# A change to a kernel

A Trainium2 kernel in Tile for eight cores. Each change is traced through the code before it is run; then its result is given, and at the end why.

## The inputs

From the reference program:

~~~python
kernel_name = 'mk_flamingo_gated_d1_seqx_r2_4d1db9'
~~~

The reference program's inputs, by name, type and shape, before any split over the cores:

~~~text
x: bfloat16 [8, 512, 512]
ctx_1024: bfloat16 [8, 512, 512]
g_xattn: bfloat16 [1]
g_ffn: bfloat16 [1]
L0_xattn_Wq: bfloat16 [512, 512]
L0_xattn_bq: bfloat16 [512]
L0_xattn_Wk: bfloat16 [512, 512]
L0_xattn_bk: bfloat16 [512]
L0_xattn_Wv: bfloat16 [512, 512]
L0_xattn_bv: bfloat16 [512]
L0_xattn_Wo: bfloat16 [512, 512]
L0_xattn_bo: bfloat16 [512]
L0_ffn_Wr: bfloat16 [512, 8]
L0_ffn_br: bfloat16 [8]
L0_ffn_W1: bfloat16 [8, 512, 2048]
L0_ffn_b1: bfloat16 [8, 2048]
L0_ffn_W2: bfloat16 [8, 2048, 512]
L0_ffn_b2: bfloat16 [8, 512]
~~~

## The kernel

This version passes the check below. Parts that the changes do not touch are left out, as marked.

~~~python
import math
import numpy as np
import concourse.bass as bass
from concourse import mybir
from concourse.masks import make_identity
from concourse.libnrt import ArmIdentity, PhysicalAddress, get_dma_mask_from_physical
F32 = mybir.dt.float32
BF = mybir.dt.bfloat16
U32 = mybir.dt.uint32
I32 = mybir.dt.int32
ACT = mybir.ActivationFunctionType
ALU = mybir.AluOpType
AX = mybir.AxisListType
GROUPS = [list(range(8))]
ARMS = 512
CAP = 615
SLOTS = 640
NKEY = 32
KBITS = (5, 10, 15, 20, 24)
ROUNDS = len(KBITS)
BIG = 1.0e6
SAFE = 60.0 * 60.0 * 32.0
def input_shard_spec():
    s = ("core_a", "core_b", "hbm")
    return {
        "x": (s, None, None),
        "ctx_1024": (s, None, None),
        "L0_ffn_W1": (s, None, None),
        "L0_ffn_b1": (s, None),
        "L0_ffn_W2": (s, None, None),
        "L0_ffn_b2": (s, None),
    }
# ... lines 33 to 35 left out
    at = 0
    def add(name, a):
        nonlocal at
        a = np.asarray(a, np.float32)
        if a.ndim == 1:
            a = np.broadcast_to(a[None, :], (128, a.shape[0]))
        parts.append(a)
        cols[name] = (at, at + a.shape[1])
        at += a.shape[1]
# ... lines 45 to 56 left out
def kernel(tc, ins, outs):
    nc = tc.nc
    V, S, G, T = nc.vector, nc.scalar, nc.gpsimd, nc.tensor
# ... lines 60 to 63 left out
    with contextlib.ExitStack() as es:
        sb = es.enter_context(tc.sbuf_pool(name="sb", bufs=1))
        wk = es.enter_context(tc.sbuf_pool(name="wk", bufs=3))
        dr = es.enter_context(tc.tile_pool(name="dr", bufs=1, space=bass.MemoryType.DRAM))
        pa_cm = tc.sbuf_pool(name="pa", bufs=1)
        pa = pa_cm.__enter__()
        pa_cm2 = tc.sbuf_pool(name="wkP", bufs=12)
        wkP = pa_cm2.__enter__()
        psS = es.enter_context(tc.psum_pool(name="psS", bufs=2))
        psO = es.enter_context(tc.psum_pool(name="psO", bufs=2))
        psG = es.enter_context(tc.psum_pool(name="psG", bufs=2))
        pid = nc.sync.partition_id()
        es.enter_context(tc.manual_schedule())
        x_sb = pa.tile([128, 4, 512], BF, name="x_sb")
        xv = ins["x"][0].rearrange("(t p) d -> p t d", p=128)
        wT = {nm: pa.tile([128, 4, 512], BF, name="T_" + nm) for nm in ("Wk", "ctx", "Wq", "Wv", "Wo")}
        src = {"Wk": ins["L0_xattn_Wk"][:, :], "ctx": ins["ctx_1024"][0], "Wq": ins["L0_xattn_Wq"][:, :],
               "Wv": ins["L0_xattn_Wv"][:, :], "Wo": ins["L0_xattn_Wo"][:, :]}
        def load_T(nm, lo=0, hi=512):
            nc.sync.dma_start_transpose(out=wT[nm][:, :, lo:hi], in_=src[nm][lo:hi, :])
        brow = sb.tile([24, 128], BF, name="brow")
        g2 = sb.tile([128, 2], BF, name="g2")
        bv_b = pa.tile([128, 512], BF, name="bv_b")
        bo_b = pa.tile([128, 512], BF, name="bo_b")
        br_b = sb.tile([128, 8], BF, name="br_b")
        wr = sb.tile([128, 4, 8], BF, name="wr")
        b2r = sb.tile([128, 512], BF, name="b2r")
        wsink2 = sb.tile([128, 8], F32, name="wsink2")
        ct = sb.tile([128, ctab.shape[1]], F32, name="ct")
        w1 = sb.tile([128, 4, 2048], BF, name="w1")
        w2 = sb.tile([128, 16, 512], BF, name="w2")
# ... lines 95 to 114 left out
        def C(name):
            a, b = ccol[name]
            return ct[:, a:b]
        ones_bf = sb.tile([128, 128], BF, name="ones_bf")
        V.memset(ones_bf[:], 1.0)
        warm = pa.tile([128, 512], BF, name="warm")
        V.memset(warm[:], 0.0)
        nhalf = sb.tile([128, 8], F32, name="nhalf")
        G.memset(nhalf[:], -0.5)
        ident = sb.tile([128, 128], BF, name="ident")
        make_identity(nc, ident[:])
        identf = pa.tile([128, 128], F32, name="identf")
        G.tensor_copy(identf[:], ident[:])
        ej = pa.tile([128, 4, 32], BF, name="ej")
# ... lines 129 to 131 left out
        tg = sb.tile([128, 2], F32, name="tg")
        S.activation(tg[:], nhalf[:, 0:2], ACT.Tanh)
        pw = psO.tile([128, 512], F32, name="po")
        def spin(n):
            for i in range(n):
                T.matmul(pw[:], lhsT=ones_bf[:], rhs=warm[:], start=True, stop=True)
        spin(12)
        bias = sb.tile([128, 24], F32, name="bias")
        pb = psG.tile([128, 4, 128], BF, name="pg")
        T.transpose(pb[:, 0, 0:24], brow[:], ident[0:24, 0:24])
        S.copy(bias[:], pb[:, 0, 0:24])
        def transpose4(src_, dst, cp):
            pt = psG.tile([128, 4, 128], BF, name="pg")
            for dc in range(4):
                T.transpose(pt[:, dc, :], src_[:, dc * 128:(dc + 1) * 128], ident[:])
            cp(dst, pt[:])
        def ln_stats(src_):
            st = wk.tile([128, 6], F32, name="st")
            mv = wk.tile([128, 4], F32, name="mv")
            V.bn_stats(st[:], src_)
            V.bn_aggr(mv[:, 0:2], st[:])
            V.tensor_scalar(out=mv[:, 2:3], in0=mv[:, 1:2], scalar1=1e-5, scalar2=None, op0=ALU.add)
            G.tensor_tensor(out=mv[:, 3:4], in0=mv[:, 2:3], in1=nhalf[:, 0:1], op=ALU.pow)
            return mv
        def ln_apply(src_, dst, mv):
            V.tensor_scalar(out=dst, in0=src_, scalar1=mv[:, 0:1], scalar2=mv[:, 3:4], op0=ALU.subtract, op1=ALU.mult)
        xn = pa.tile([128, 4, 512], BF, name="xn")
        xnT = pa.tile([128, 4, 512], BF, name="xnT")
        QT = pa.tile([128, 4, 512], BF, name="QT")
        KT = pa.tile([128, 4, 512], BF, name="KT")
        Vt = pa.tile([128, 4, 512], BF, name="Vt")
        sqK = pa.tile([128, 4, 512], BF, name="sqK")
        sqQ = pa.tile([128, 4, 512], BF, name="sqQ")
        xb = pa.tile([128, 4, 512], F32, name="xb")
        tbo = pa.tile([128, 512], F32, name="tbo")
        OT = pa.tile([128, 4, 512], BF, name="OT")
        x2 = sb.tile([128, 4, 512], F32, name="x2")
        xn2 = sb.tile([128, 4, 512], BF, name="xn2")
        logits = sb.tile([128, 4, 8], F32, name="logits")
        gsend = sb.tile([128, 8, 4], F32, name="gsend")
        oh1 = sb.tile([128, 4, 8], F32, name="oh1")
        oh2 = sb.tile([128, 4, 8], F32, name="oh2")
        ppool = pa
        scale = 1.0 / math.sqrt(32.0)
        def proj_T(dst, w, rhs, j, bcol, eng, lo=0, hi=512):
            pq = psG.tile([128, 512], F32, name="pg")
            for dc in range(4):
                T.matmul(pq[:, 0:hi - lo], lhsT=w[:, dc, j * 128:(j + 1) * 128], rhs=rhs[:, dc, lo:hi], start=(dc == 0), stop=(dc == 3))
            if eng == "act":
                S.activation(dst[:, j, lo:hi], pq[:, 0:hi - lo], ACT.Identity, bias=bias[:, bcol:bcol + 1], scale=1.0)
            else:
                V.tensor_scalar(out=dst[:, j, lo:hi], in0=pq[:, 0:hi - lo], scalar1=bias[:, bcol:bcol + 1], scalar2=None, op0=ALU.add)
        def K(j, eng="dve"):
            proj_T(KT, wT["Wk"], wT["ctx"], j, 4 + j, eng)
            G.tensor_tensor(out=sqK[:, j], in0=KT[:, j], in1=KT[:, j], op=ALU.mult)
        def Q(j, qc, eng="dve"):
            proj_T(QT, wT["Wq"], xnT, j, j, eng, qc * 256, qc * 256 + 256)
            if qc == 1:
                G.tensor_tensor(out=sqQ[:, j], in0=QT[:, j], in1=QT[:, j], op=ALU.mult)
        def proj_V(kt):
            pv_ = psG.tile([128, 512], F32, name="pg")
            for dc in range(4):
                T.matmul(pv_[:], lhsT=wT["ctx"][:, dc, kt * 128:(kt + 1) * 128], rhs=wT["Wv"][:, dc, :], start=(dc == 0), stop=(dc == 3))
            V.tensor_tensor(out=Vt[:, kt, :], in0=pv_[:], in1=bv_b[:], op=ALU.add)
        units = [(qc, j, kh, pr) for qc in range(2) for j in range(4) for kh in range(2) for pr in range(2)]
        def scores(u):
            qc, j, kh, pr = u
            ps = psS.tile([128, 2, 512], F32, name="ps")
            for kl in range(2):
                kt = kh * 2 + kl
                for i in range(2):
                    r = 32 * (2 * pr + i)
                    T.matmul(ps[:, i, kl * 256:(kl + 1) * 256], lhsT=KT[r:r + 32, j, kt * 128:(kt + 1) * 128],
                             rhs=QT[r:r + 32, j, qc * 256:(qc + 1) * 256], start=True, stop=True, tile_position=(r, 0))
            return ps
        def expo(ps):
            P = wkP.tile([128, 2, 512], BF, name="P")
            S.activation(P[:], ps[:], ACT.Exp, scale=scale)
            return P
        os_t = {}
        Ou = pa.tile([128, 4, 256], F32, name="Ou")
        Ssb = pa.tile([128, 256], F32, name="Ssb")
        Rq = pa.tile([128, 2, 4, 4], F32, name="Rq")
        Rw = pa.tile([128, 2, 4, 4, 32], F32, name="Rw")
        def pv(qc, j, kh, Ps):
            if kh == 0 and j == 0 and qc == 0:
                os_t[1] = psO.tile([128, 2, 256], F32, name="po")
            if kh == 0 and (j % 2 == 0 or qc == 1):
                os_t[0] = psO.tile([128, 2, 256], F32, name="po")
            os_ = os_t[0]
            sm_ = os_t[1][:, 0, :] if qc == 0 else os_[:, 1, :]
            o_ = os_[:, j % 2, :] if qc == 0 else os_[:, 0, :]
            for kl in range(2):
                kt = kh * 2 + kl
                first = kt == 0
                last = kt == 3
                for h in range(4):
                    T.matmul(o_[32 * h:32 * h + 32, :], lhsT=Vt[:, kt, (4 * j + h) * 32:(4 * j + h + 1) * 32],
                             rhs=Ps[h // 2][:, h % 2, kl * 256:(kl + 1) * 256],
                             start=(first and (j % 2 == 0 or qc == 1)), stop=last, tile_position=(0, 32 * h), skip_group_check=True)
                for h in range(4):
                    T.matmul(sm_[32 * h:32 * h + 32, :], lhsT=(ej[:, j, :] if qc == 0 else ones_bf[:, 0:32]),
                             rhs=Ps[h // 2][:, h % 2, kl * 256:(kl + 1) * 256],
                             start=(first and j == 0 and qc == 0), stop=(last and (j == 3 or qc == 1)), tile_position=(0, 32 * h), skip_group_check=True)
            if kh == 1 and qc == 0:
                V.tensor_copy(Ou[:, j, :], o_)
                if j == 3:
                    V.tensor_copy(Ssb[:], sm_)
            if kh == 1 and qc == 1:
                rc = wk.tile([128, 256], F32, name="rc")
                for c0, c1 in (((0, 256),) if j < 3 else ((0, 128), (128, 256))):
                    V.reciprocal(rc[:, c0:c1], sm_[:, c0:c1])
                    V.tensor_tensor(out=OT[:, j, 256 + c0:256 + c1], in0=o_[:, c0:c1], in1=rc[:, c0:c1], op=ALU.mult)
        def norm_T(qc, big):
            pt = psG.tile([128, 2, 128], F32, name="pg")
            for t in range(2):
                T.transpose(pt[:, t, :], Ssb[:, t * 128:(t + 1) * 128], identf[:])
            V.reciprocal(Rq[:].rearrange("p t j h -> p t h j"), pt[:].rearrange("p t (h c) -> p t h c", c=32)[:, :, :, 0:4])
            big(Rw[:, 0], Rq[:, 0].unsqueeze(3).to_broadcast([128, 4, 4, 32]))
            big(Rw[:, 1], Rq[:, 1].unsqueeze(3).to_broadcast([128, 4, 4, 32]))
        def norm_R(qc, j0):
            pr_ = psG.tile([128, 2, 256], F32, name="pg")
            for jj in range(2):
                for t in range(2):
                    T.matmul(pr_[:, jj, t * 128:(t + 1) * 128], lhsT=Rw[:, t, j0 + jj].rearrange("p h c -> p (h c)"), rhs=identf[:],
                             start=True, stop=True)
            V.tensor_tensor(out=OT[:, j0:j0 + 2, qc * 256:(qc + 1) * 256], in0=pr_[:], in1=Ou[:, j0:j0 + 2, :], op=ALU.mult)
        tails = {}
        def tail_A(tt):
            py = psG.tile([128, 512], F32, name="pg")
            for j in range(4):
                T.matmul(py[:], lhsT=OT[:, j, tt * 128:(tt + 1) * 128], rhs=wT["Wo"][:, j, :], start=(j == 0), stop=(j == 3))
            V.scalar_tensor_tensor(out=x2[:, tt], in0=py[:], scalar=tg[:, 0:1], in1=xb[:, tt], op0=ALU.mult, op1=ALU.add)
            tails[tt] = ln_stats(x2[:, tt])
        def tail_N(tt):
            ln_apply(x2[:, tt], xn2[:, tt], tails[tt])
        def tail_B(tt, cp):
            xT = wk.tile([128, 4, 128], BF, name="xT")
            transpose4(xn2[:, tt], xT[:], cp)
            tails[tt] = xT
        def tail_C(tt):
            xT = tails[tt]
            pl = psG.tile([128, 8], F32, name="pg")
            for dc in range(4):
                T.matmul(pl[:], lhsT=xT[:, dc, :], rhs=wr[:, dc, :], start=(dc == 0), stop=(dc == 3))
            V.tensor_tensor(out=logits[:, tt, :], in0=pl[:], in1=br_b[:], op=ALU.add)
        def gate(t0, t1):
            n = t1 - t0
            srt = wk.tile([128, 4, 8], F32, name="srt")
            ids = wk.tile([128, 4, 8], U32, name="ids")
            idf = wk.tile([128, 4, 8], F32, name="idf")
            ex = wk.tile([128, 4, 8], F32, name="ex")
            sm = wk.tile([128, 4], F32, name="sm")
            for tt in range(t0, t1):
                V.max(out=srt[:, tt, :], in_=logits[:, tt, :])
            V.tensor_tensor(out=ex[:, t0:t1], in0=logits[:, t0:t1], in1=srt[:, t0:t1, 0:1].to_broadcast([128, n, 8]), op=ALU.subtract)
            S.activation(ex[:, t0:t1], ex[:, t0:t1], ACT.Exp)
            for tt in range(t0, t1):
                V.max_index(out=ids[:, tt, :], in_max=srt[:, tt, :], in_values=logits[:, tt, :])
            V.tensor_copy(idf[:, t0:t1], ids[:, t0:t1])
            i8 = C("iota8").unsqueeze(1).to_broadcast([128, n, 8])
            V.tensor_tensor(out=oh1[:, t0:t1], in0=i8, in1=idf[:, t0:t1, 0:1].to_broadcast([128, n, 8]), op=ALU.is_equal)
            V.tensor_tensor(out=oh2[:, t0:t1], in0=i8, in1=idf[:, t0:t1, 1:2].to_broadcast([128, n, 8]), op=ALU.is_equal)
            V.reduce_sum(out=sm[:, t0:t1], in_=ex[:, t0:t1], axis=AX.X)
            V.reciprocal(sm[:, t0:t1], sm[:, t0:t1])
            msk = wk.tile([128, 4, 8], F32, name="msk")
            V.tensor_tensor(out=msk[:, t0:t1], in0=oh1[:, t0:t1], in1=oh2[:, t0:t1], op=ALU.add)
            V.tensor_tensor(out=ex[:, t0:t1], in0=ex[:, t0:t1], in1=sm[:, t0:t1].unsqueeze(2).to_broadcast([128, n, 8]), op=ALU.mult)
            V.tensor_tensor(out=gsend[:].rearrange("p e t -> p t e")[:, t0:t1], in0=ex[:, t0:t1], in1=msk[:, t0:t1], op=ALU.mult)
        qk = sb.tile([128, 4], F32, name="qk")
        flag = sb.tile([1, 1], I32, name="flag")
        blk = pa.tile([128, 32], BF, name="blk")
        okh = pa.tile([128, 1], BF, name="okh")
        def bound(sq, col):
            pg_ = psG.tile([128, 512], F32, name="pg")
            for j in range(4):
                T.matmul(pg_[32 * j:32 * j + 32, :], lhsT=blk[:], rhs=sq[:, j, :], start=True, stop=True, tile_position=(0, 32 * j), skip_group_check=True)
            V.reduce_max(out=qk[:, col:col + 1], in_=pg_[:], axis=AX.X)
        def bound_ok():
            V.tensor_tensor(out=qk[:, 2:3], in0=qk[:, 0:1], in1=qk[:, 1:2], op=ALU.mult)
            V.tensor_scalar(out=okh[:], in0=qk[:, 2:3], scalar1=SAFE, scalar2=None, op0=ALU.is_le)
        def bound_flag():
            pf = psG.tile([128, 8], F32, name="pg")
            T.matmul(pf[0:1, 0:1], lhsT=okh[:], rhs=ones_bf[:, 0:1], start=True, stop=True)
            V.tensor_copy(flag[:], pf[0:1, 0:1])
        def ln1(tt):
            mv = ln_stats(x_sb[:, tt])
            return mv
        def ln1_apply(tt, mv, cp):
            ln_apply(x_sb[:, tt], xn[:, tt], mv)
            transpose4(xn[:, tt], xnT[:, :, tt * 128:(tt + 1) * 128], cp)
        mvs = {}
        for tt in range(2):
            mvs[tt] = ln1(tt)
        for tt in range(2):
            ln_apply(x_sb[:, tt], xn[:, tt], mvs[tt])
        K(0, "act")
        K(1, "dve")
        transpose4(xn[:, 0], xnT[:, :, 0:128], V.tensor_copy)
        transpose4(xn[:, 1], xnT[:, :, 128:256], V.tensor_copy)
        Q(0, 0, "dve")
        wsink = pa.tile([128, 8], F32, name="wsink")
        def base():
            S.activation(tg[:], g2[:], ACT.Tanh)
            G.tensor_copy(blk[:], C("blk"))
            G.tensor_scalar(out=tbo[:], in0=bo_b[:], scalar1=tg[:, 0:1], scalar2=None, op0=ALU.mult)
            for tt in range(4):
                G.tensor_tensor(out=xb[:, tt], in0=tbo[:], in1=x_sb[:, tt], op=ALU.add)
        def xT(tt):
            transpose4(xn[:, tt], xnT[:, :, tt * 128:(tt + 1) * 128], V.tensor_copy)
        bg = {
            0: [lambda: K(2), lambda: V.tensor_copy(wsink[:], pw[:, 0:8])],
            1: [lambda: proj_V(0)],
            2: [lambda: Q(1, 0)],
            3: [lambda: proj_V(1)],
            4: [lambda: proj_V(2), lambda: mvs.update({2: ln1(2)})],
            5: [lambda: proj_V(3), lambda: mvs.update({3: ln1(3)})],
            6: [lambda: Q(2, 0), lambda: [ln_apply(x_sb[:, t], xn[:, t], mvs[t]) for t in (2, 3)], lambda: base()],
            7: [lambda: K(3)],
            8: [lambda: xT(2)],
            9: [lambda: Q(3, 0)],
            10: [lambda: xT(3)],
            11: [lambda: Q(0, 1)],
            12: [lambda: Q(1, 1)],
            13: [lambda: Q(2, 1)],
            14: [lambda: Q(3, 1)],
            15: [lambda: bound(sqK, 0)],
            17: [lambda: norm_T(0, G.tensor_copy)],
            18: [lambda: bound(sqQ, 1)],
            19: [lambda: norm_R(0, 0), bound_ok],
            20: [lambda: norm_R(0, 2)],
            22: [lambda: tail_A(0)],
            23: [lambda: tail_N(0), bound_flag],
            24: [lambda: tail_A(1)],
            25: [lambda: tail_N(1)],
            26: [lambda: tail_B(0, V.tensor_copy)],
            28: [lambda: tail_C(0), lambda: tail_B(1, V.tensor_copy)],
            30: [lambda: tail_C(1)],
            31: [lambda: gate(0, 2)],
        }
        pvs = {4: [0], 6: [1], 8: [2], 9: [3], 10: [4], 12: [5]}
        for m in range(6, 16):
# ... lines 374 to 376 left out
        for n in range(32):
            nxt = scores(units[n + 1]) if n + 1 < 32 else None
            Ps[n] = expo(cur)
            cur = nxt
            for m in pvs.get(n, []):
                qc, j, kh, pr = units[2 * m]
                pv(qc, j, kh, (Ps[2 * m], Ps[2 * m + 1]))
# ... lines 384 to 386 left out
        def exact_attention():
            with tc.For_i(0, 4, 1) as qt, tc.For_i(0, 4, 1) as j:
                qs = wk.tile([128, 1, 128], BF, name="qs_")
                ks = wk.tile([128, 1, 512], BF, name="ks_")
                vs = wk.tile([128, 4, 128], BF, name="vs_")
                ot = wk.tile([128, 1, 128], BF, name="ot_")
                V.tensor_copy(qs[:], QT[:, bass.ds(j, 1), bass.ds(qt * 128, 128)])
                V.tensor_copy(ks[:], KT[:, bass.ds(j, 1), :])
                V.tensor_copy(vs[:], Vt[:, :, bass.ds(j * 128, 128)])
                for i in range(4):
                    r = 32 * i
                    ps = psS.tile([128, 2, 512], F32, name="ps")
                    T.matmul(ps[:, 0, :], lhsT=qs[r:r + 32, 0, :], rhs=ks[r:r + 32, 0, :], start=True, stop=True, tile_position=(r, 0))
                    mx = wk.tile([128, 4], F32, name="mx")
                    V.reduce_max(out=mx[:, 0:1], in_=ps[:, 0, :], axis=AX.X)
                    V.tensor_scalar(out=mx[:, 1:2], in0=mx[:, 0:1], scalar1=-scale, scalar2=None, op0=ALU.mult)
                    Pf = wk.tile([128, 512], F32, name="Pf")
                    S.activation(Pf[:], ps[:, 0, :], ACT.Exp, bias=mx[:, 1:2], scale=scale, accum_out=mx[:, 2:3])
                    V.reciprocal(mx[:, 3:4], mx[:, 2:3])
                    Pn = wk.tile([128, 512], BF, name="Pn")
                    V.tensor_scalar(out=Pn[:], in0=Pf[:], scalar1=mx[:, 3:4], scalar2=None, op0=ALU.mult)
                    PT = wk.tile([128, 4, 128], BF, name="PT")
                    transpose4(Pn[:], PT[:], V.tensor_copy)
                    po = psO.tile([128, 2, 256], F32, name="po")
                    for kt in range(4):
                        T.matmul(po[r:r + 32, 0, 0:128], lhsT=vs[:, kt, r:r + 32], rhs=PT[:, kt, :],
                                 start=(kt == 0), stop=(kt == 3), tile_position=(0, r), skip_group_check=True)
                    V.tensor_copy(ot[r:r + 32, 0, :], po[r:r + 32, 0, 0:128])
                V.tensor_copy(OT[:, bass.ds(j, 1), bass.ds(qt * 128, 128)], ot[:])
            for tt in range(2):
                tail_A(tt)
                tail_N(tt)
                tail_B(tt, V.tensor_copy)
                tail_C(tt)
            gate(0, 2)
        safe = nc.values_load(flag[0:1, 0:1], min_val=0, max_val=128)
        with tc.If(safe < 128):
            exact_attention()
        tail_A(2)
        tail_N(2)
        tail_A(3)
        tail_B(2, S.copy)
        tail_N(3)
        tail_C(2)
        tail_B(3, S.copy)
        tail_C(3)
        gate(2, 4)
        pa_cm2.__exit__(None, None, None)
        pa_cm.__exit__(None, None, None)
        pb_ = es.enter_context(tc.sbuf_pool(name="pb", bufs=1, reuse_waits="tile"))
        xall = dr.tile([4, 8, 128, 512], BF, name="xall")
        R = sb.tile([128, 8, 4], F32, name="R")
        with tc.collective(replica_groups=GROUPS, shared_outs=[xall[:], R[:]], sems=5) as cc:
            cc.remote_dma_broadcast_einops(R[:], gsend[:], remote_sem=cc.sems[4], rearrange="R p S f -> S p R f")
            for tt in range(4):
                cc.remote_dma_broadcast_einops(xall[tt], xn2[:, tt, :], remote_sem=cc.sems[tt], repeat="R p f -> S R p f")
            cc.wait_inc(cc.sems[4], 16, acquire=[R[:]])
            for tt in range(4):
                cc.wait_inc(cc.sems[tt], 16, acquire=[xall[tt]])
        Rf = R[:].rearrange("p b t -> p (b t)")
        tab = sb.tile([128, 66], F32, name="tab")
        G.tensor_copy(tab[:, 64:65], C("pcol"))
        G.tensor_copy(tab[:, 32:64], Rf)
        zero32 = sb.tile([128, 32], F32, name="zero32")
        G.memset(zero32[:], 0.0)
        pw2 = psO.tile([128, 512], F32, name="po")
        def spin2(n):
            for i in range(n):
                T.matmul(pw2[:], lhsT=ones_bf[:], rhs=w1[:, 0, 0:512], start=True, stop=True)
        lo = sb.tile([128, 1], F32, name="lo")
        V.memset(lo[:], 1e-30)
        W = [2.0 ** -b for b in KBITS]
        thr = wk.tile([128, NKEY], F32, name="thr")
        V.tensor_scalar(out=thr[:], in0=C("kp1"), scalar1=W[0], scalar2=None, op0=ALU.mult)
        spin2(4)
        for r in range(ROUNDS):
            nk = NKEY if r < ROUNDS - 1 else NKEY // 2
            cmp = wk.tile([128, 32, NKEY], BF, name="cmp")
            V.tensor_tensor(out=cmp[:, :, 0:nk], in0=Rf.unsqueeze(2).to_broadcast([128, 32, nk]),
                            in1=thr[:, 0:nk].unsqueeze(1).to_broadcast([128, 32, nk]), op=ALU.is_ge)
            pc = psG.tile([128, 4, NKEY], F32, name="pg")
# ... lines 468 to 473 left out
            if r + 1 < ROUNDS:
                bthr = wk.tile([128, NKEY], F32, name="bthr")
                V.tensor_scalar(out=bthr[:], in0=C("kp1"), scalar1=W[r + 1], scalar2=lo[:], op0=ALU.mult, op1=ALU.add)
            cnt = wk.tile([128, NKEY], F32, name="cnt")
            V.reduce_sum(out=cnt[:, 0:nk], in_=pc[:, :, 0:nk].rearrange("p a k -> p k a"), axis=AX.X)
            sel = wk.tile([128, NKEY], F32, name="sel")
            nsel = wk.tile([128, 1], F32, name="nsel")
            V.tensor_scalar(out=sel[:, 0:nk], in0=cnt[:, 0:nk], scalar1=float(CAP) - 0.5, scalar2=None, op0=ALU.is_ge, op1=ALU.add, accum_out=nsel[:])
            if r + 1 < ROUNDS:
                thr = wk.tile([128, NKEY], F32, name="thr")
                V.scalar_tensor_tensor(out=thr[:], in0=nsel[:].to_broadcast([128, NKEY]), scalar=W[r], in1=bthr[:], op0=ALU.mult, op1=ALU.add)
        V.scalar_tensor_tensor(out=lo[:], in0=nsel[:], scalar=W[-1], in1=lo[:], op0=ALU.mult, op1=ALU.add)
        mask = sb.tile([128, 32], F32, name="mask")
        V.tensor_scalar(out=mask[:], in0=Rf, scalar1=lo[:], scalar2=None, op0=ALU.is_ge)
        cs = sb.tile([128, 32], F32, name="cs")
        V.tensor_tensor_scan(out=cs[:], data0=mask[:], data1=zero32[:], initial=0.0, op0=ALU.add, op1=ALU.add)
        pbase = psG.tile([128, 8], F32, name="pg")
        T.matmul(pbase[:, 0:1], lhsT=C("tri"), rhs=cs[:, 31:32], start=True, stop=True)
        spin2(3)
        be = sb.tile([128, 2], F32, name="be")
        V.tensor_copy(be[:, 0:1], pbase[:, 0:1])
        V.tensor_tensor(out=be[:, 1:2], in0=pbase[:, 0:1], in1=cs[:, 31:32], op=ALU.add)
        V.scalar_tensor_tensor(out=tab[:, 0:32], in0=cs[:], scalar=be[:, 0:1], in1=mask[:], op0=ALU.add, op1=ALU.mult)
        oh_a = sb.tile([128, SLOTS], F32, name="oh_a")
        OH = sb.tile([128, SLOTS], F32, name="OH")
        er = sb.tile([128, 5, 32], F32, name="er")
        gt = sb.tile([128, 5, 32], F32, name="gt")
        tgs = sb.tile([128, 5, 32], F32, name="tgs")
        rowf = sb.tile([128, 5], F32, name="rowf")
        gs = sb.tile([128, 5], F32, name="gs")
        rowi = sb.tile([128, 5], I32, name="rowi")
        xg = pb_.tile([128, 5, 512], BF, name="xg")
        xrows = xall[:].rearrange("t b p d -> (t b p) d")
        SL = ((0, 2), (2, 5))
        pts = []
        def onehot(c0, c1):
            V.tensor_scalar(out=oh_a[:, c0 * 128:c1 * 128], in0=C("iota")[:, c0 * 128:c1 * 128], scalar1=be[:, 0:1], scalar2=None, op0=ALU.is_ge)
            V.scalar_tensor_tensor(out=OH[:, c0 * 128:c1 * 128], in0=C("iota")[:, c0 * 128:c1 * 128], scalar=be[:, 1:2],
                                   in1=oh_a[:, c0 * 128:c1 * 128], op0=ALU.is_lt, op1=ALU.mult)
            pt = psG.tile([128, 3, 66], F32, name="pg")
            for c in range(c0, c1):
                T.matmul(pt[:, c - c0, 0:65], lhsT=OH[:, c * 128:(c + 1) * 128], rhs=tab[:, 0:65], start=True, stop=True)
            pts.append(pt)
        def rows(k):
            (c0, c1), pt = SL[k], pts[k]
            for c in range(c0, c1):
                V.scalar_tensor_tensor(out=er[:, c], in0=pt[:, c - c0, 0:32], scalar=C("slot1")[:, c:c + 1], in1=C("frow"),
                                       op0=ALU.is_equal, op1=ALU.mult, accum_out=rowf[:, c:c + 1])
            V.tensor_tensor(out=rowi[:, c0:c1], in0=rowf[:, c0:c1], in1=pt[:, 0:c1 - c0, 64], op=ALU.add)
            for c in range(c0, c1):
                G.indirect_dma_start(out=xg[:, c, :], out_offset=None, in_=xrows,
                                     in_offset=bass.IndirectOffsetOnAxis(ap=rowi[:, c:c + 1].bitcast(U32), axis=0))
        def gates(k):
            (c0, c1), pt = SL[k], pts[k]
            V.tensor_copy(tgs[:, c0:c1], pt[:, 0:c1 - c0, 32:64])
            for c in range(c0, c1):
                V.scalar_tensor_tensor(out=gt[:, c], in0=pt[:, c - c0, 0:32], scalar=C("slot1")[:, c:c + 1], in1=tgs[:, c],
                                       op0=ALU.is_equal, op1=ALU.mult, accum_out=gs[:, c:c + 1])
        onehot(0, 2)
        spin2(6)
        rows(0)
        onehot(2, 5)
        spin2(8)
        rows(1)
        gates(0)
        gates(1)
        V.tensor_scalar(out=gs[:], in0=gs[:], scalar1=tg[:, 1:2], scalar2=None, op0=ALU.mult)
        slot = sb.tile([128, 32], F32, name="slot")
        V.tensor_scalar(out=slot[:], in0=cs[:], scalar1=be[:, 0:1], scalar2=-1.0, op0=ALU.add, op1=ALU.add)
        ok = sb.tile([128, 32], F32, name="ok")
        V.scalar_tensor_tensor(out=ok[:], in0=slot[:], scalar=float(CAP) - 0.5, in1=mask[:], op0=ALU.is_lt, op1=ALU.mult)
        ssend = sb.tile([128, 8, 4], F32, name="ssend")
        ssf = ssend[:].rearrange("p b t -> p (b t)")
        V.scalar_tensor_tensor(out=ssf, in0=slot[:], scalar=-BIG, in1=ok[:], op0=ALU.add, op1=ALU.mult)
        V.tensor_scalar(out=ssf, in0=ssf, scalar1=BIG, scalar2=None, op0=ALU.add)
        b2g = pb_.tile([128, 5, 512], F32, name="b2g")
        Q = sb.tile([128, 8, 4], F32, name="Q")
        with tc.collective(replica_groups=GROUPS, shared_outs=[Q[:]], sems=1) as cc:
            cc.remote_dma_broadcast_einops(Q[:], ssend[:], remote_sem=cc.sems[0], rearrange="R p S f -> S p R f")
            cc.wait_inc(cc.sems[0], 16, acquire=[Q[:]])
        for c in range(5):
            G.tensor_scalar(out=b2g[:, c], in0=b2r[:], scalar1=gs[:, c:c + 1], scalar2=None, op0=ALU.mult)
        S.copy(wsink2[:], pw2[:, 0:8])
        xgT = pb_.tile([128, 4, SLOTS], BF, name="xgT")
        hT = pb_.tile([128, 16, SLOTS], BF, name="hT")
        def mm1(lo_, hi_):
            n_ = hi_ - lo_
            for hh in range(16):
                ph = psS.tile([128, 2, 512], F32, name="ps")
                for dc in range(4):
                    T.matmul(ph[:, 0, 0:n_], lhsT=w1[:, dc, hh * 128:(hh + 1) * 128], rhs=xgT[:, dc, lo_:hi_],
                             start=(dc == 0), stop=(dc == 3))
                S.activation(hT[:, hh, lo_:hi_], ph[:, 0, 0:n_], ACT.Silu, bias=bias[:, 8 + hh:9 + hh], scale=1.0)
        for c in range(2):
            transpose4(xg[:, c, :], xgT[:, :, c * 128:(c + 1) * 128], V.tensor_copy)
        mm1(0, 256)
        for c in range(2, 5):
            transpose4(xg[:, c, :], xgT[:, :, c * 128:(c + 1) * 128], V.tensor_copy)
        mm1(256, CAP)
        ybuf = [dr.tile([8, SLOTS, 256], BF, name="ybuf%d" % h) for h in range(2)]
        qo = sb.tile([128, 8, 4], F32, name="qo")
        V.tensor_tensor(out=qo[:], in0=Q[:], in1=C("eoff").unsqueeze(2).to_broadcast([128, 8, 4]), op=ALU.add)
        yi = sb.tile([128, 2, 4], I32, name="yi")
        for k, oh in enumerate((oh1, oh2)):
            qm = wk.tile([128, 4, 8], F32, name="qm")
            V.tensor_tensor(out=qm[:], in0=qo[:].rearrange("p e t -> p t e"), in1=oh[:], op=ALU.mult)
            qs = wk.tile([128, 4], F32, name="qs")
            V.reduce_sum(out=qs[:], in_=qm[:], axis=AX.X)
            V.tensor_copy(yi[:, k, :], qs[:])
        yg = [pb_.tile([128, 2, 4, 256], BF, name="yg%d" % h) for h in range(2)]
        fall = [pb_.tile([128, 4, 8, 256], BF, name="fall%d" % h) for h in range(2)]
        fin = [pb_.tile([128, 4, 256], BF, name="fin%d" % h) for h in range(2)]
# ... lines 586 to 588 left out
        ylast = [pb_.tile([128, 256], BF, name="ylast%d" % h) for h in range(2)]
        for h in range(2):
            G.memset(ylast[h][:], 0.0)
        def mm2(h, c):
            m = min(128, CAP - c * 128)
            py = psO.tile([128, 512], F32, name="po")
            for hh in range(16):
                T.matmul(py[0:m, 0:256], lhsT=hT[:, hh, c * 128:c * 128 + m], rhs=w2[:, hh, h * 256:(h + 1) * 256], start=(hh == 0), stop=(hh == 15))
            yo = ylast[h] if m < 128 else wk.tile([128, 256], BF, name="yo")
            V.scalar_tensor_tensor(out=yo[0:m, :], in0=py[0:m, 0:256], scalar=gs[0:m, c:c + 1], in1=b2g[0:m, c, h * 256:(h + 1) * 256],
                                   op0=ALU.mult, op1=ALU.add)
            return yo
        def chip(arm):
            lo = int(arm) - int(arm) % 8
            by_rank = {}
            for k in range(lo, lo + 8):
                by_rank[ArmIdentity(k, n=ARMS).logical % 8] = k % 128
            return by_rank
        def bcast(cc, sem, h, c, yo):
            cc.remote_dma_broadcast_einops(ybuf[h][:, c * 128:(c + 1) * 128, :], yo[:], remote_sem=sem, repeat="R p f -> S R p f")
        with tc.collective(replica_groups=GROUPS, shared_outs=[ybuf[0][:]], sems=1) as cc:
            for c in range(5):
                bcast(cc, cc.sems[0], 0, c, mm2(0, c))
            cc.wait_inc(cc.sems[0], 80, acquire=[ybuf[0][:]])
        with tc.collective(replica_groups=GROUPS, shared_outs=[ybuf[1][:], fall[0][:], fall[1][:]], sems=6) as cc:
            def gather(h, tt):
                yrows = ybuf[h][:].rearrange("e s d -> (e s) d")
                for k in range(2):
                    G.indirect_dma_start(out=yg[h][:, k, tt, :], out_offset=None, in_=yrows,
                                         in_offset=bass.IndirectOffsetOnAxis(ap=yi[:, k, tt:tt + 1].bitcast(U32), axis=0),
                                         oob_is_err=False)
            def combine(h, tt):
                t1 = wk.tile([128, 256], F32, name="t1")
                V.tensor_tensor(out=t1[:], in0=x2[:, tt, h * 256:(h + 1) * 256], in1=yg[h][:, 0, tt, :], op=ALU.add)
                V.tensor_tensor(out=fin[h][:, tt], in0=t1[:], in1=yg[h][:, 1, tt, :], op=ALU.add)
            def send(h, tts, sem):
                for arm in tc.SwitchCoreId([mybir.EngineType.Pool], n=ARMS):
                    rank, ids = arm.logical % 8, chip(arm)
                    if rank:
                        to = PhysicalAddress.from_phys(ids[0], node_id=arm.node_id_4)
                        for tt in tts:
                            cc.remote_dma(fall[h][:, tt, rank, :], fin[h][:, tt, :], remote_sem=cc.sems[sem], pid=to.pnc, routing_id=to.rid,
                                          dma_engine_mask=get_dma_mask_from_physical(int(arm) % 128, ids[0]))
                    else:
                        n = len(tts) * sum(get_dma_mask_from_physical(ids[r], ids[0]).bit_count() for r in range(1, 8))
                        cc.wait_inc(cc.sems[sem], n, acquire=[fall[h][:, tts[0]:tts[-1] + 1]])
            for c in range(4):
                bcast(cc, cc.sems[0], 1, c, mm2(1, c))
                gather(0, c)
            for tt in range(2):
                combine(0, tt)
            send(0, [0, 1], 1)
            bcast(cc, cc.sems[0], 1, 4, mm2(1, 4))
            cc.wait_inc(cc.sems[0], 80, acquire=[ybuf[1][:]])
            for tt in range(2, 4):
                combine(0, tt)
            send(0, [2, 3], 2)
            gather(1, 0)
            gather(1, 1)
            combine(1, 0)
            combine(1, 1)
            gather(1, 2)
            send(1, [0, 1], 3)
            gather(1, 3)
            combine(1, 2)
            combine(1, 3)
            send(1, [2], 4)
            send(1, [3], 5)
        ov = out.rearrange("b (t p) (h d) -> p t b h d", p=128, h=2)
        with tc.If(pid == 0):
            for h in range(2):
                for tt in range(4):
                    nc.sync.dma_start(out=ov[:, tt, 0, h, :], in_=fin[h][:, tt])
                    nc.sync.dma_start(out=ov[:, tt, 1:8, h, :], in_=fall[h][:, tt, 1:8])
~~~

## The check

Each version is built for the chip and then run in the instruction-level simulator with its race detector on. The run must end, and the outputs must be finite and agree with the reference within bounds. A version can fail by a data race, a semaphore race, a deadlock, NaN or inf, wrong values, a read of memory that it has not written, or a refusal by the build. The simulator fills memory that was never written with NaN and refuses most reads of bytes that still belong to an earlier tile. Tile gives a tile its slot at its first write; tiles of one tag take their slots in the order in which the code first writes them, while other ready work may be reordered; a deadlock over slots is found when the kernel is built. The race detector takes semaphore waits and drains, with what follows from them, as order. Queue order serves between TensorE's matmuls and transposes, except in the row-tile case below; on another engine it does not order a compute instruction's write after an earlier compute instruction's read, whatever the distance. It also counts as data races, when nothing orders them, two engines on one PSUM bank and 32-partition quadrant, reads included; two matmuls from different row tiles of one tiling mode into one bank and quadrant; and two Pool instructions in which different Q7 cores both read or both write the same 16 partitions, the cores being counted from each operand's start partition. A wait on an engine's compute instruction covers its earlier compute instructions. Most reads of SBUF or PSUM bytes last written under another tensor's name are refused, padding included.

## Change 1, to the kernel above

~~~diff
--- before.py
+++ after.py
@@ -162,8 +162,10 @@
         Vt = pa.tile([128, 4, 512], BF, name="Vt")
         sqK = pa.tile([128, 4, 512], BF, name="sqK")
         sqQ = pa.tile([128, 4, 512], BF, name="sqQ")
-        xb = pa.tile([128, 4, 512], F32, name="xb")
         tbo = pa.tile([128, 512], F32, name="tbo")
+        tboh = pa.tile([128, 512], BF, name="tboh")
+        tb2 = pa.tile([64, 512], BF, name="tb2")
+        G.memset(tb2[:], 0.0)
         OT = pa.tile([128, 4, 512], BF, name="OT")
         x2 = sb.tile([128, 4, 512], F32, name="x2")
         xn2 = sb.tile([128, 4, 512], BF, name="xn2")
@@ -214,13 +216,13 @@
         Rq = pa.tile([128, 2, 4, 4], F32, name="Rq")
         Rw = pa.tile([128, 2, 4, 4, 32], F32, name="Rw")
         def pv(qc, j, kh, Ps):
-            if kh == 0 and j == 0 and qc == 0:
+            direct = qc == 1 and j == 3
+            if kh == 0 and j == 0:
                 os_t[1] = psO.tile([128, 2, 256], F32, name="po")
-            if kh == 0 and (j % 2 == 0 or qc == 1):
+            if kh == 0 and j % 2 == 0:
                 os_t[0] = psO.tile([128, 2, 256], F32, name="po")
-            os_ = os_t[0]
-            sm_ = os_t[1][:, 0, :] if qc == 0 else os_[:, 1, :]
-            o_ = os_[:, j % 2, :] if qc == 0 else os_[:, 0, :]
+            sm_ = os_t[1][:, 1 if direct else 0, :]
+            o_ = os_t[0][:, j % 2, :]
             for kl in range(2):
                 kt = kh * 2 + kl
                 first = kt == 0
@@ -228,43 +230,57 @@
                 for h in range(4):
                     T.matmul(o_[32 * h:32 * h + 32, :], lhsT=Vt[:, kt, (4 * j + h) * 32:(4 * j + h + 1) * 32],
                              rhs=Ps[h // 2][:, h % 2, kl * 256:(kl + 1) * 256],
-                             start=(first and (j % 2 == 0 or qc == 1)), stop=last, tile_position=(0, 32 * h), skip_group_check=True)
+                             start=(first and j % 2 == 0), stop=last, tile_position=(0, 32 * h), skip_group_check=True)
                 for h in range(4):
-                    T.matmul(sm_[32 * h:32 * h + 32, :], lhsT=(ej[:, j, :] if qc == 0 else ones_bf[:, 0:32]),
+                    T.matmul(sm_[32 * h:32 * h + 32, :], lhsT=(ones_bf[:, 0:32] if direct else ej[:, j, :]),
                              rhs=Ps[h // 2][:, h % 2, kl * 256:(kl + 1) * 256],
-                             start=(first and j == 0 and qc == 0), stop=(last and (j == 3 or qc == 1)), tile_position=(0, 32 * h), skip_group_check=True)
-            if kh == 1 and qc == 0:
+                             start=(first and j == 0), stop=(last and (j == 3 or (qc == 1 and j == 2))), tile_position=(0, 32 * h), skip_group_check=True)
+            if kh == 1 and not direct:
                 V.tensor_copy(Ou[:, j, :], o_)
-                if j == 3:
+                if j == (2 if qc else 3):
                     V.tensor_copy(Ssb[:], sm_)
-            if kh == 1 and qc == 1:
+            if kh == 1 and direct:
                 rc = wk.tile([128, 256], F32, name="rc")
-                for c0, c1 in (((0, 256),) if j < 3 else ((0, 128), (128, 256))):
+                for c0, c1 in ((0, 128), (128, 256)):
                     V.reciprocal(rc[:, c0:c1], sm_[:, c0:c1])
-                    V.tensor_tensor(out=OT[:, j, 256 + c0:256 + c1], in0=o_[:, c0:c1], in1=rc[:, c0:c1], op=ALU.mult)
+                    V.scalar_tensor_tensor(out=OT[:, j, 256 + c0:256 + c1], in0=o_[:, c0:c1], scalar=tg[:, 0:1], in1=rc[:, c0:c1], op0=ALU.mult, op1=ALU.mult)
         def norm_T(qc, big):
             pt = psG.tile([128, 2, 128], F32, name="pg")
             for t in range(2):
                 T.transpose(pt[:, t, :], Ssb[:, t * 128:(t + 1) * 128], identf[:])
-            V.reciprocal(Rq[:].rearrange("p t j h -> p t h j"), pt[:].rearrange("p t (h c) -> p t h c", c=32)[:, :, :, 0:4])
-            big(Rw[:, 0], Rq[:, 0].unsqueeze(3).to_broadcast([128, 4, 4, 32]))
-            big(Rw[:, 1], Rq[:, 1].unsqueeze(3).to_broadcast([128, 4, 4, 32]))
-        def norm_R(qc, j0):
+            n = 3 if qc else 4
+            V.reciprocal(Rq[:, :, 0:n].rearrange("p t j h -> p t h j"), pt[:].rearrange("p t (h c) -> p t h c", c=32)[:, :, :, 0:n])
+            V.tensor_scalar(out=Rq[:, :, 0:n], in0=Rq[:, :, 0:n], scalar1=tg[:, 0:1], scalar2=None, op0=ALU.mult)
+            for t in range(2):
+                big(Rw[:, t, 0:n], Rq[:, t, 0:n].unsqueeze(3).to_broadcast([128, n, 4, 32]))
+        def norm_R(qc, j0, nj=2):
             pr_ = psG.tile([128, 2, 256], F32, name="pg")
-            for jj in range(2):
+            for jj in range(nj):
                 for t in range(2):
                     T.matmul(pr_[:, jj, t * 128:(t + 1) * 128], lhsT=Rw[:, t, j0 + jj].rearrange("p h c -> p (h c)"), rhs=identf[:],
                              start=True, stop=True)
-            V.tensor_tensor(out=OT[:, j0:j0 + 2, qc * 256:(qc + 1) * 256], in0=pr_[:], in1=Ou[:, j0:j0 + 2, :], op=ALU.mult)
+            V.tensor_tensor(out=OT[:, j0:j0 + nj, qc * 256:(qc + 1) * 256], in0=pr_[:, 0:nj], in1=Ou[:, j0:j0 + nj, :], op=ALU.mult)
         tails = {}
+        def tail_P(tt):
+            py = psG.tile([128, 512], F32, name="pg")
+            T.matmul(py[:], lhsT=ident[:], rhs=x_sb[:, tt], start=True, stop=False)
+            T.matmul(py[:], lhsT=ones_bf[0:64, :], rhs=tb2[:], start=False, stop=False)
+            tails[tt] = py
         def tail_A(tt):
-            py = psG.tile([128, 512], F32, name="pg")
+            py = tails[tt]
             for j in range(4):
-                T.matmul(py[:], lhsT=OT[:, j, tt * 128:(tt + 1) * 128], rhs=wT["Wo"][:, j, :], start=(j == 0), stop=(j == 3))
-            V.scalar_tensor_tensor(out=x2[:, tt], in0=py[:], scalar=tg[:, 0:1], in1=xb[:, tt], op0=ALU.mult, op1=ALU.add)
-            tails[tt] = ln_stats(x2[:, tt])
-        def tail_N(tt):
-            ln_apply(x2[:, tt], xn2[:, tt], tails[tt])
+                T.matmul(py[:], lhsT=OT[:, j, tt * 128:(tt + 1) * 128], rhs=wT["Wo"][:, j, :], start=False, stop=(j == 3))
+            mv = ln_stats(py[:])
+            S.copy(x2[:, tt], py[:])
+            tails[tt] = mv
+        def tail_N(tt, eng="dve"):
+            mv = tails[tt]
+            if eng == "act":
+                nm = wk.tile([128, 1], F32, name="nm")
+                V.scalar_tensor_tensor(out=nm[:], in0=mv[:, 0:1], scalar=-1.0, in1=mv[:, 3:4], op0=ALU.mult, op1=ALU.mult)
+                S.activation(xn2[:, tt], x2[:, tt], ACT.Identity, bias=nm[:], scale=mv[:, 3:4])
+            else:
+                ln_apply(x2[:, tt], xn2[:, tt], mv)
         def tail_B(tt, cp):
             xT = wk.tile([128, 4, 128], BF, name="xT")
             transpose4(xn2[:, tt], xT[:], cp)
@@ -335,8 +351,9 @@
             S.activation(tg[:], g2[:], ACT.Tanh)
             G.tensor_copy(blk[:], C("blk"))
             G.tensor_scalar(out=tbo[:], in0=bo_b[:], scalar1=tg[:, 0:1], scalar2=None, op0=ALU.mult)
-            for tt in range(4):
-                G.tensor_tensor(out=xb[:, tt], in0=tbo[:], in1=x_sb[:, tt], op=ALU.add)
+            G.tensor_copy(tboh[:], tbo[:])
+            G.tensor_copy(tb2[0:1, :], tbo[0:1, :])
+            G.tensor_tensor(out=tb2[32:33, :], in0=tbo[32:33, :], in1=tboh[32:33, :], op=ALU.subtract)
         def xT(tt):
             transpose4(xn[:, tt], xnT[:, :, tt * 128:(tt + 1) * 128], V.tensor_copy)
         bg = {
@@ -360,14 +377,17 @@
             18: [lambda: bound(sqQ, 1)],
             19: [lambda: norm_R(0, 0), bound_ok],
             20: [lambda: norm_R(0, 2)],
+            21: [lambda: tail_P(0)],
             22: [lambda: tail_A(0)],
-            23: [lambda: tail_N(0), bound_flag],
+            23: [lambda: tail_N(0), bound_flag, lambda: tail_P(1)],
             24: [lambda: tail_A(1)],
             25: [lambda: tail_N(1)],
             26: [lambda: tail_B(0, V.tensor_copy)],
-            28: [lambda: tail_C(0), lambda: tail_B(1, V.tensor_copy)],
-            30: [lambda: tail_C(1)],
-            31: [lambda: gate(0, 2)],
+            27: [lambda: tail_C(0), lambda: tail_B(1, V.tensor_copy)],
+            28: [lambda: tail_C(1)],
+            29: [lambda: norm_T(1, G.tensor_copy), lambda: gate(0, 2)],
+            30: [lambda: norm_R(1, 0)],
+            31: [lambda: norm_R(1, 2, 1)],
         }
         pvs = {4: [0], 6: [1], 8: [2], 9: [3], 10: [4], 12: [5]}
         for m in range(6, 16):
@@ -411,26 +431,39 @@
                     for kt in range(4):
                         T.matmul(po[r:r + 32, 0, 0:128], lhsT=vs[:, kt, r:r + 32], rhs=PT[:, kt, :],
                                  start=(kt == 0), stop=(kt == 3), tile_position=(0, r), skip_group_check=True)
-                    V.tensor_copy(ot[r:r + 32, 0, :], po[r:r + 32, 0, 0:128])
+                    V.tensor_scalar(out=ot[r:r + 32, 0, :], in0=po[r:r + 32, 0, 0:128], scalar1=tg[r:r + 32, 0:1], scalar2=None, op0=ALU.mult)
                 V.tensor_copy(OT[:, bass.ds(j, 1), bass.ds(qt * 128, 128)], ot[:])
-            for tt in range(2):
+            for tt in range(4):
+                tail_P(tt)
                 tail_A(tt)
                 tail_N(tt)
                 tail_B(tt, V.tensor_copy)
                 tail_C(tt)
             gate(0, 2)
+            gate(2, 4)
         safe = nc.values_load(flag[0:1, 0:1], min_val=0, max_val=128)
+        pwt = psS.tile([128, 2, 512], F32, name="ps")
+        def spin3(n):
+            for i in range(n):
+                T.matmul(pwt[:, 0, :], lhsT=ones_bf[:], rhs=warm[:], start=True, stop=True)
+        tail_P(2)
+        tail_P(3)
+        spin3(3)
+        tail_A(2)
+        tail_A(3)
+        tail_N(2)
+        tail_N(3, "act")
+        spin3(5)
+        tail_B(2, V.tensor_copy)
+        tail_C(2)
+        tail_B(3, V.tensor_copy)
+        tail_C(3)
+        spin3(5)
+        S.copy(wsink[:], pwt[:, 0, 0:8])
+        gate(2, 4)
         with tc.If(safe < 128):
             exact_attention()
-        tail_A(2)
-        tail_N(2)
-        tail_A(3)
-        tail_B(2, S.copy)
-        tail_N(3)
-        tail_C(2)
-        tail_B(3, S.copy)
-        tail_C(3)
-        gate(2, 4)
+        S.activation(wsink2[:], nhalf[:], ACT.Silu)
         pa_cm2.__exit__(None, None, None)
         pa_cm.__exit__(None, None, None)
         pb_ = es.enter_context(tc.sbuf_pool(name="pb", bufs=1, reuse_waits="tile"))
@@ -535,6 +568,10 @@
         onehot(2, 5)
         spin2(8)
         rows(1)
+        xgT = pb_.tile([128, 4, SLOTS], BF, name="xgT")
+        transpose4(xg[:, 0, :], xgT[:, :, 0:128], V.tensor_copy)
+        S.copy(wsink2[:], pw2[:, 0:8])
+        transpose4(xg[:, 1, :], xgT[:, :, 128:256], S.copy)
         gates(0)
         gates(1)
         V.tensor_scalar(out=gs[:], in0=gs[:], scalar1=tg[:, 1:2], scalar2=None, op0=ALU.mult)
@@ -553,23 +590,23 @@
             cc.wait_inc(cc.sems[0], 16, acquire=[Q[:]])
         for c in range(5):
             G.tensor_scalar(out=b2g[:, c], in0=b2r[:], scalar1=gs[:, c:c + 1], scalar2=None, op0=ALU.mult)
-        S.copy(wsink2[:], pw2[:, 0:8])
-        xgT = pb_.tile([128, 4, SLOTS], BF, name="xgT")
         hT = pb_.tile([128, 16, SLOTS], BF, name="hT")
-        def mm1(lo_, hi_):
+        def xg_T(c, cp):
+            transpose4(xg[:, c, :], xgT[:, :, c * 128:(c + 1) * 128], cp)
+        def mm1(lo_, hi_, between):
             n_ = hi_ - lo_
-            for hh in range(16):
+            for i in range(8):
                 ph = psS.tile([128, 2, 512], F32, name="ps")
-                for dc in range(4):
-                    T.matmul(ph[:, 0, 0:n_], lhsT=w1[:, dc, hh * 128:(hh + 1) * 128], rhs=xgT[:, dc, lo_:hi_],
-                             start=(dc == 0), stop=(dc == 3))
-                S.activation(hT[:, hh, lo_:hi_], ph[:, 0, 0:n_], ACT.Silu, bias=bias[:, 8 + hh:9 + hh], scale=1.0)
-        for c in range(2):
-            transpose4(xg[:, c, :], xgT[:, :, c * 128:(c + 1) * 128], V.tensor_copy)
-        mm1(0, 256)
-        for c in range(2, 5):
-            transpose4(xg[:, c, :], xgT[:, :, c * 128:(c + 1) * 128], V.tensor_copy)
-        mm1(256, CAP)
+                for a in range(2):
+                    hh = 2 * i + a
+                    for dc in range(4):
+                        T.matmul(ph[:, a, 0:n_], lhsT=w1[:, dc, hh * 128:(hh + 1) * 128], rhs=xgT[:, dc, lo_:hi_],
+                                 start=(dc == 0), stop=(dc == 3))
+                    S.activation(hT[:, hh, lo_:hi_], ph[:, a, 0:n_], ACT.Silu, bias=bias[:, 8 + hh:9 + hh], scale=1.0)
+                for f in between.get(i, ()):
+                    f()
+        mm1(0, 256, {4: [lambda: xg_T(2, V.tensor_copy)], 5: [lambda: xg_T(3, V.tensor_copy)], 6: [lambda: xg_T(4, V.tensor_copy)]})
+        mm1(256, CAP, {})
         ybuf = [dr.tile([8, SLOTS, 256], BF, name="ybuf%d" % h) for h in range(2)]
         qo = sb.tile([128, 8, 4], F32, name="qo")
         V.tensor_tensor(out=qo[:], in0=Q[:], in1=C("eoff").unsqueeze(2).to_broadcast([128, 8, 4]), op=ALU.add)
@@ -610,7 +647,7 @@
             for c in range(5):
                 bcast(cc, cc.sems[0], 0, c, mm2(0, c))
             cc.wait_inc(cc.sems[0], 80, acquire=[ybuf[0][:]])
-        with tc.collective(replica_groups=GROUPS, shared_outs=[ybuf[1][:], fall[0][:], fall[1][:]], sems=6) as cc:
+        with tc.collective(replica_groups=GROUPS, shared_outs=[ybuf[1][:], fall[0][:], fall[1][:]], sems=7) as cc:
             def gather(h, tt):
                 yrows = ybuf[h][:].rearrange("e s d -> (e s) d")
                 for k in range(2):
@@ -635,25 +672,18 @@
             for c in range(4):
                 bcast(cc, cc.sems[0], 1, c, mm2(1, c))
                 gather(0, c)
-            for tt in range(2):
+            combine(0, 0)
+            bcast(cc, cc.sems[0], 1, 4, mm2(1, 4))
+            cc.wait_inc(cc.sems[0], 80, acquire=[ybuf[1][:]])
+            for tt in range(1, 4):
                 combine(0, tt)
             send(0, [0, 1], 1)
-            bcast(cc, cc.sems[0], 1, 4, mm2(1, 4))
-            cc.wait_inc(cc.sems[0], 80, acquire=[ybuf[1][:]])
-            for tt in range(2, 4):
-                combine(0, tt)
             send(0, [2, 3], 2)
-            gather(1, 0)
-            gather(1, 1)
-            combine(1, 0)
-            combine(1, 1)
-            gather(1, 2)
-            send(1, [0, 1], 3)
-            gather(1, 3)
-            combine(1, 2)
-            combine(1, 3)
-            send(1, [2], 4)
-            send(1, [3], 5)
+            for tt in range(4):
+                gather(1, tt)
+            for tt in range(4):
+                combine(1, tt)
+                send(1, [tt], 3 + tt)
         ov = out.rearrange("b (t p) (h d) -> p t b h d", p=128, h=2)
         with tc.If(pid == 0):
             for h in range(2):
~~~

### Trace

1. The hunks, in order.
   - SBUF pool pa: `xb` goes; `tboh` [128,512] BF, `tb2` [64,512] BF and a Pool memset of `tb2` come.
   - `pv`: qc 1 now shares psO banks as qc 0 did. `direct` marks qc 1, j 3, whose sums use `os_t[1][:, 1, :]`.
   - `norm_T`/`norm_R`: handle 3 j's for qc 1 and fold in `tg`.
   - `tail_P`/`tail_A`: psG tile `py` is opened early. x and the bias enter through TensorE. Statistics read PSUM. `tail_N` gains an ACT form with `nm`.
   - `base`: Pool fills `tb2` rows 0 and 32.
   - `bg`: among entries 21 to 31, some are new and some are renumbered.
   - `exact_attention`: scales by `tg` and redoes four tails, after the normal tails. `spin3` uses a psS tile `pwt`.
   - After `rows(1)`: `xgT` and two `transpose4` calls (psG) now stand before `gates`.
   - `mm1`: two banks per psS tile, with transposes interleaved.
   - Last collective: 7 semaphores, reordered sends.

2. `tb2`: do rows 0 and 32 sum to `tbo`? Row 0 gets the BF rounding of `tbo` row 0. Row 32 gets `tbo[32:33] - tboh[32:33]`, the remainder. The memset zeroes the other 62 rows, and `lhsT=ones_bf[0:64, :]` adds all 64. `bo_b` is loaded in unseen lines; its use as a free-axis bias implies equal rows. The sum is right.

3. Pool cores: the subtract starts at partition 32, so its core 0 serves partitions 32 to 47, which core 2 serves in full-height instructions. It reads `tboh`, written by the copy two instructions earlier, so it has a read-after-write dependency on that copy; the wait also covers the multiply and the memset. The copy into `tb2[0:1]` between uses core 0 on partitions 0 to 15. The next Pool instruction is `sqK` of `K(3)` at n=7, whose core 2 reads partitions 32 to 47 of `KT`. Its data wait is on VectorE, and no printed dependency links it to the subtract. The Trainium skill's GPSIMD page says consecutive Pool instructions are not a barrier between Q7 cores. This stays a possible race; whether Tile adds a wait here is not shown.

4. `pv`, psO: for qc 1, j 0, kt 0, `start` clears the bits of each quadrant in both banks. j 1 writes columns 256 to 511 of `os_t[0]` without start, finds clear bits and overwrites. j 2 takes a new tile with start. j 3 sums go to columns 256 to 511 of `os_t[1]`, also clear since j 0, so they overwrite at kt 0 and add at kt 1 to 3. The Trainium skill's PSUM page states this first-matmul idiom. Slots: each new `os_t[0]` follows `Ou` copies already issued, and the second `os_t[1]` follows the first `Ssb` copy. No cycle.

5. `Ou` and `Ssb` reuse: could qc 1 overwrite `Ou[:, 0]` before `norm_R(0, 0)` at n=19? m=9 is qc 1, j 0, kh 1. Lines 374 to 376 are left out; the printed entries m=4 at 10 and m=5 at 12 fit 2m+2, which would give 20. m=13 would fall at 28, before `norm_T(1)` at 29. The printed places are consistent with safe order.

6. `norm_T(1)`: n=3, so `Rq[:, :, 0:3]` and columns 0:3 of each 32 match; column 3, which holds zeros, is not inverted. `norm_R(1, 2, 1)` writes only j=2, and j=3 comes from the direct branch. `tg` enters exactly once on each path, including `ot` in the exact path.

7. `tail_P` holds one psG slot from 21 to 22, and another from 23 to 24. At 23 `bound_flag` takes its tile before `tail_P(1)`, while `py` 0 is released by the statistics and copy issued at 22. `tail_P(2)` and `tail_P(3)` take both slots, and nothing needs psG until `tail_B(2)`, after both `tail_A`. It closes. `bn_stats` on VectorE and `S.copy` on ScalarE read one bank; Tile serialises same-bank pairs of two engines within a tensor.

8. `tail_N(3, "act")`: `nm` = -mean * rstd as bias, with rstd as scale, equals the subtract-and-multiply form. `nm` is written just before. `tails[tt]` passes py, mv, xT in that order on every path. The exact path rewrites `OT`, `x2`, `xn2`, `logits` and `gsend` wholly, so its later position is consistent.

9. After `rows(1)`: psG has `bufs=2`, tag "pg". `onehot(0, 2)` gives `pts[0]` one slot and `onehot(2, 5)` gives `pts[1]` the other. Their last readers are in `gates(0)` and `gates(1)`: `V.tensor_copy(tgs[:, c0:c1], pt[:, 0:c1 - c0, 32:64])` and the products on `pt[:, c - c0, 0:32]`. The new `transpose4(xg[:, 0, :], xgT[:, :, 0:128], V.tensor_copy)` stands before both and makes a third "pg" tile.

10. Does anything free a slot first? `rows(0)` and `rows(1)` read the tiles but are not the last readers. The transpose's first write therefore needs `gates(0)` to have run. Its evacuation is a VectorE copy that precedes `gates(0)` in VectorE's written order. Kept in that order, the copy waits for the transpose, the transpose waits for the slot, and the slot waits for `gates(0)` behind the copy. That is a cycle on every timing. Before the change, both `gates` preceded every later `transpose4`.

11. Could reordering break the cycle? `gates(0)` depends only on `pts`, `ct` and its own outputs, so a scheduler free to move it ahead would escape. The kernel enters `es.enter_context(tc.manual_schedule())`, and its hand-placed `bg` slots suggest written order is kept. The meaning of that call is not printed, so this is the main uncertainty.

12. `mm1`: `ph[:, a]` for a=0,1 are separate banks, and widths 256 and 359 fit. Transposes 2 to 4 precede `mm1(256, CAP, ...)`. The `wsink2` copy follows the last `spin2`, so `pw2` is released before `mm2`.

13. The last collective: semaphores 1 and 2 serve h 0 and 3 to 6 serve h 1, within `sems=7`, one send group each. `gather(1, tt)` follows the wait for 80, which is five broadcasts of 16. `combine(0, 0)` needs only gather 0. No fault.

14. Weighing: the psG cycle of steps 9 to 10 follows on every schedule if written order holds, and would be met at the build, before any simulated race. The Pool pair of step 3 ranks second. The forecast is a deadlock over psG slots.

Verdict before the run: it deadlocks (chance of passing: 30 in 100).

### Result

The version deadlocked.

~~~text
concourse.bass_interp.DeadlockException: Deadlock detected!
Tile pg_1630 (needed by I-1631, InstMatmult from kernel.py::146) is waiting for a slot of tag 'pg' (without tag= or offset=, a tile's tag is its name) of pool 'psG' (bufs=2); all of that tag's slots are held by pg_1584, pg_1604.
If the tiles on a line above must be live at the same time, raise bufs= for their tag or give some of them another tag.
Core 0, ins I-1632, InstMatmult from kernel.py::146 deadlocked waiting for instruction I-1631, InstMatmult from kernel.py::146 to start in instruction I-1632
Core 0, ins I-1633, InstMatmult from kernel.py::146 deadlocked waiting for instruction I-1631, InstMatmult from kernel.py::146 to start in instruction I-1633
Core 0, ins I-1635, InstTensorCopy from kernel.py::147 deadlocked waiting for instruction I-1634, InstMatmult from kernel.py::146 to complete in instruction I-1635
Core 0, ins I-1635, InstTensorCopy from kernel.py::147 deadlocked waiting for instruction I-1631, InstMatmult from kernel.py::146 to complete in instruction I-1635
Core 0, ins I-1635, InstTensorCopy from kernel.py::147 deadlocked waiting for instruction I-1632, InstMatmult 
~~~

## Trying a fix

Steps 9 to 11 found this fault: `pg_1630` is the first new `transpose4` tile, `pg_1584` and `pg_1604` are `pts[0]` and `pts[1]`, and `I-1635` is the VectorE copy ahead of `gates(0)`. Only `gates(0)` must move ahead, so both transposes stay early.

~~~diff
--- before.py
+++ after.py
@@ -569,9 +569,9 @@
         spin2(8)
         rows(1)
+        gates(0)
         xgT = pb_.tile([128, 4, SLOTS], BF, name="xgT")
         transpose4(xg[:, 0, :], xgT[:, :, 0:128], V.tensor_copy)
         S.copy(wsink2[:], pw2[:, 0:8])
         transpose4(xg[:, 1, :], xgT[:, :, 128:256], S.copy)
-        gates(0)
         gates(1)
         V.tensor_scalar(out=gs[:], in0=gs[:], scalar1=tg[:, 1:2], scalar2=None, op0=ALU.mult)
~~~

`gates(0)` needs nothing from the transposes, so it ends the use of `pts[0]` and frees one psG slot. The second transpose can take that slot after the first evacuation, or the one that `gates(1)` frees; neither waits on the other in a circle. No space is added. The main risk is the Pool pair of step 3, which the build deadlock hid: the subtract at partition 32 runs unordered beside full-height Pool instructions. Chance of passing: 57 in 100.

The patched version passed the check.

The run confirms that one early `gates(0)` breaks the cycle; it does not show which slot the second transpose takes, and the patched version was not run on a chip. The patch cures the fault. It gives up having the first evacuation ahead of `gates(0)` on VectorE. Moving both `gates` calls would also serve. The forecast's "runs unordered beside full-height Pool instructions" is too wide: the subtract is ordered after the full-height copy into `tboh`, which it reads.

## Why change 1 failed

A slot of a rotating tag is freed only after the last access of its tile. That is how Tile releases a tile, and the passing run bears it out, since the patch only moves one tile's last reads ahead of the new allocation. That the written order was kept on VectorE fits the kernel's `tc.manual_schedule()`. Before the change, both `gates` calls preceded every later `transpose4`.

On a chip. The build stops while the instructions are being ordered, so no program exists and nothing reaches a chip.

The trace in hindsight. Steps 9 and 10 decided it. Step 11's open doubt, whether ordering would let `gates(0)` pass the copy, is settled: the build deadlocked. Step 14's guess that the cycle is met before any simulated race also held.

Step 5 rested on lines left out, as it said, and step 2 on unseen loads of `bo_b`. Step 6's zeros in column 3 rest on how `ej` is filled, which is not printed either.

Step 3's doubt about the Pool subtract from partition 32 beside `sqK` of `K(3)` was left open by the failing run. The patched version leaves those lines untouched, so it has the same pair, and it passed the check.

To carry over. When a change moves an allocation of a rotating tag ahead of the last reads of earlier tiles of that tag, count the tiles still to be read against `bufs` at that point. Check also whether those reads wait, through data or through their place on an engine, for work that needs the new tile, such as its evacuation.
